# A change to a kernel

A Trainium2 kernel in raw Bass. Each change is traced through the code before it is run; then its result is given, and at the end why.

## The inputs

From the reference program:

~~~python
kernel_name = 'mk_prb_d1_jaxref_r8_4b669b'
~~~

The reference program's inputs, by name, type and shape:

~~~text
L0_attn_x: float32 [16, 512, 128]
L0_attn_W_qkv: float32 [128, 3072]
L0_attn_b_qkv: float32 [3072]
L0_attn_W_out: float32 [1024, 128]
L0_attn_b_out: float32 [128]
L0_ffn_wqkv: float32 [2, 128, 1536]
L0_ffn_q_scale: float32 [2, 64]
L0_ffn_k_scale: float32 [2, 64]
L0_ffn_wo: float32 [2, 512, 128]
L0_ffn_ln_g: float32 [2, 128]
L0_ffn_ln_b: float32 [2, 128]
L0_ffn_w1: float32 [2, 128, 682]
L0_ffn_b1: float32 [2, 682]
L0_ffn_w2: float32 [2, 341, 128]
L0_ffn_b2: float32 [2, 128]
~~~

## The kernel

This version passes the check below. Parts that the changes do not touch are left out, as marked.

~~~python
import itertools
import numpy as np
from contextlib import ExitStack
import concourse.bass as bass
from concourse import mybir
F32 = mybir.dt.float32
F32R = mybir.dt.float32r
BF16 = mybir.dt.bfloat16
ALU = mybir.AluOpType
ACT = mybir.ActivationFunctionType
AX = mybir.AxisListType
BATCH, SEQ, DIM = 16, 512, 128
P = 128
TILES = SEQ // P
HEAD = 64
HEADS = 16
PAIRS = HEADS * HEAD // P
WINDOW = 64
DEPTH = 2
LHEADS = 8
LPAIRS = LHEADS * HEAD // P
INNER = LHEADS * HEAD
HID = int(DIM * 4 * 2 / 3)
HID_CHUNKS = [(c, min(P, HID - c)) for c in range(0, HID, P)]
BAND = P + WINDOW
BLOCK = WINDOW
BLOCKS = SEQ // BLOCK
QK_SCALE = 8.0
EPS = 1e-5
MASK_ROW = 16000.0
MASK_CAUSAL = -5.0
MASK_BAND = -float(2.0 ** 110)
CAUSAL_AT = [0, 512, 1024, 896]
CAUSAL_USES = [(0, 512, [(0, 0)]), (512, 512, [(1, 0), (3, 384)]), (1024, 256, [(2, 0)])]
MAX_USES = [[(0, 0), (1, P)], [(2, 0)], [(3, 0)]]
A_ROUND = [("a_proj", 1), ("a_st", 0), ("a_ot", -1), ("a_max", 1), ("a_out", -1), ("a_pv", 0, 0),
           ("a_neg", 1), ("a_pv", 0, 1)]
F_ROUND = [("f_st", 0), ("f_max", 1), ("f_ot", -1), ("f_pv", 0, 0), ("f_neg", 1), ("f_pv", 0, 1)]
F_FRONT = [("f_q", 0), ("f_k", 0), ("f_v", 0), ("f_q", 1), ("f_qt", 0), ("f_k", 1), ("f_kt", 0), ("f_v", 1),
           ("f_q", 2), ("f_qt", 1), ("f_k", 2), ("f_kt", 1), ("f_v", 2), ("f_q", 3), ("f_qt", 2), ("f_k", 3), ("f_kt", 2),
           ("f_v", 3), ("f_qt", 3), ("f_kt", 3)]
RING = 8
def both(us):
    return [("pe", u, (), (2 * k, 2 * k + 1), ()) for k, u in enumerate(us)]
STEPS = {
# ... lines 46 to 66 left out
    "f_pv": [("pe", 0.64, (), (0,), ()), ("dve", 0.65, (0,), (), (0,))],
    "f_ot": [("pe", 0.46, (), (0,), ()), ("act", 0.62, (0,), (), (0,))],
    "f_wo": [("pe", 3.45, (), (0,), ()), ("dve", 1.45, (0,), (), (0,))],
    "f_mean": [("pe", 0.87, (), (0,), ()), ("act", 1.25, (0,), (), (0,))],
    "f_var": [("pe", 0.9, (), (0,), ()), ("dve", 0.15, (0,), (), (0,)), ("pool", 0.95, (1,), (), ())],
    "f_rep": [("pe", 1.0, (), (0,), ()), ("dve", 0.8, (0,), (), (0,)), ("act", 0.75, (1,), (), ())],
    "f_gate": [("pe", 0.9, (), (k,), ()) for k in range(3)] + [("act", us, (k,), (), (k,)) for k, us in enumerate((2.0, 0.7, 0.6))],
    "f_up": [("pe", 0.9, (), (0,), ()), ("dve", 0.78, (0,), (), (0,))],
    "f_down": [("pe", 2.6, (), (0,), ()), ("dve", 1.55, (0,), (), (0,))],
    "out": [("pe", 1.82, (), (0,), ()), ("dve", 0.75, (0,), (), (0,))]}
TILING = {"a_max": "rows", "a_st": "rows", "f_max": "rows", "f_st": "rows", "a_pv": "columns", "f_pv": "columns"}
CHANGE = 0.09
HOP = {"pe": 0.15, "act": 0.1, "dve": 0.15, "pool": 0.2, "sp": 0.1}
def rounds(steps, pairs, layer=()):
    return [(step[0], *layer, r + step[1], *step[2:]) for r in range(-1, pairs + 1) for step in steps
            if 0 <= r + step[1] < pairs]
def attention_round(r):
    out = []
    for step in A_ROUND:
        task = (step[0], r + step[1], *step[2:])
        if 0 <= task[1] < PAIRS:
            out.append(task)
            if task[0] == "a_proj" and task[1] % 2 == 0:
                out.append(("a_v", task[1] // 2, 0))
            elif task[0] == "a_max" and task[1] % 2 == 0:
                out.append(("a_v", task[1] // 2, 1))
    return out
def layer_tasks(l):
    start = [("norm",), ("f_first",)] if l == 0 else []
    tail = [(kind, l) for kind in ("f_wo", "f_mean", "f_var", "f_rep", "f_gate")] + [("f_up", l, j) for j in range(len(HID_CHUNKS))]
    return start + [(kind, l, t) for kind, t in F_FRONT] + rounds(F_ROUND, LPAIRS, (l,)) + tail + [("f_down", l)] + \
        ([("out",)] if l == DEPTH - 1 else [])
ATTENTION = [("xt",)] + [task for r in range(-1, PAIRS + 1) for task in attention_round(r)]
A_FRONT = ("xt", "a_proj", "a_v", "a_max", "a_neg")
STREAMS = [layer_tasks(0), layer_tasks(1), [task for task in ATTENTION if task[0] in A_FRONT],
           [task for task in ATTENTION if task[0] not in A_FRONT]]
LAST_UP = len(HID_CHUNKS) - 1
def pair_before(i, kind, p, *rest):
    return [(i, (kind, p, *rest), 0) if p >= 0 else (i - 1, (kind, p + PAIRS, *rest), 0)]
def needs(i, task):
    kind, at = task[0], task[1:]
# ... lines 108 to 111 left out
    if kind in ("a_max", "a_st"):
        return [(i, ("a_neg", *at), 99), (i, ("a_proj", *at), 99)] if kind == "a_st" else [(i, ("a_proj", *at), 99)]
    if kind in ("f_neg", "a_neg"):
        return [(i, (kind[:2] + "max", *at), 99)] + (pair_before(i, "a_st", at[0] - 2) if kind == "a_neg" else [])
    if kind in ("a_ot", "f_ot"):
        return [(i, (kind[:2] + "pv", *at, 1), 99)]
    if kind in ("f_qt", "f_kt"):
# ... lines 119 to 124 left out
        if at[1]:
            return [(i, ("f_k", at[0], at[1] - 1), 0)]
        return first + [(i + 1, ("f_k", 0, TILES - 1), 0) if at[0] else (i - 2, ("f_k", 1, TILES - 1), 0)]
    if kind == "f_mean":
        return [(i, ("f_wo", *at), 99), (i + 1, ("f_down", 0), 0) if at[0] else (i - 2, ("f_down", 1), 0)]
    if kind == "f_down":
        return [(i, ("f_up", at[0], LAST_UP), 99)] + ([] if at[0] else [(i - 1, ("f_wo", 1), 0)])
    return {
# ... lines 133 to 137 left out
        "f_k": lambda: [(i, ("f_q", *at), 0)],
        "f_st": lambda: [(i, ("f_neg", *at), 99)],
        "f_wo": lambda: [(i, ("f_ot", at[0], LPAIRS - 1), 99)],
        "f_var": lambda: [(i, ("f_mean", *at), 99)],
        "f_rep": lambda: [(i, ("f_var", *at), 99)],
        "f_gate": lambda: [(i, ("f_rep", *at), 99)],
        "f_up": lambda: [(i, ("f_gate", at[0]), 3 + at[1])],
        "xt": lambda: [(i, ("f_first",), 0), (i - 1, ("a_proj", PAIRS - 1), 1), (i - 1, ("a_v", PAIRS // 2 - 1, 1), 0)],
        "out": lambda: [(i, ("f_down", DEPTH - 1), 99), (i, ("a_out", PAIRS - 1), 99)]}.get(kind, lambda: [])()
def holds(kind, k):
    return {("f_q", 1): [("f_k", 3)], ("f_k", 1): [("f_q", 3)], ("f_q", 2): [("f_k", 5)], ("f_k", 2): [("f_q", 4)],
            ("f_q", 4): [("f_k", 6)], ("f_k", 5): [("f_q", 6)], ("f_q", 6): [("f_qt", 0)], ("f_k", 6): [("f_kt", 0)],
            ("a_st", 3): [("a_pv", 0)], ("f_st", 1): [("f_pv", 0)], ("a_ot", 1): [("a_out", 0)]}.get((kind, k), [])
LAST_OF = {kind: len(steps) - 1 for kind, steps in STEPS.items()}
CLAIMS = {kind: 1 + max((b for *_, claims, _ in steps for b in claims), default=-1) for kind, steps in STEPS.items()}
ON_PE = {kind: sum(us for engine, us, *_ in steps if engine == "pe") for kind, steps in STEPS.items()}
class Course:
    def __init__(self, idle, tiling, engines, slots, used, done, latest, at, before):
        self.tiling = tiling
        self.idle, self.engines, self.slots, self.used = idle, engines, slots, used
        self.done, self.latest, self.at, self.before = done, latest, at, before
# ... lines 159 to 161 left out
        for j, other, k in needs(i, task):
# ... lines 163 to 167 left out
        for k, (engine, us, after, claims, freed) in enumerate(STEPS[task[0]]):
# ... lines 169 to 184 left out
    def after(self, i, task, at, idle, engines, ends, read):
        slots = list(self.slots)
        for slot, t in read:
            slots[slot] = t
        done = {**self.done, (i, task): ends}
        done.pop((i - 3, task), None)
        return Course(idle, TILING.get(task[0]) if ON_PE[task[0]] else self.tiling, engines, slots, self.used + CLAIMS[task[0]], done, {**self.latest, task[0]: ends}, at,
                      (self.before, (i, task)))
# ... lines 193 to 216 left out
        for _, _, course, i, task, at, got in found:
# ... lines 218 to 226 left out
ORDER = least_idle(40, (0.0, 1.4, 1.1, 1.2), 0.2, 0.05)
PLACE = {event: k for k, event in enumerate(ORDER)}
assert len(PLACE) == len(ORDER) == BATCH * sum(len(part) for part in STREAMS)
def earlier(i, task, which):
    for k in range(PLACE[i, task] - 1, -1, -1):
        if which(ORDER[k][1]):
            return ORDER[k]
    return None, None
def before_it(i, task, other):
    return earlier(i, task, lambda t: t == other)[0]
def numbered(marks):
    return [(event, m) for event in ORDER for m in marks.get(event[1][0], ())]
class Signal:
    def __init__(self, sem, marks):
        self.sem = sem
        self.at = {name: k + 1 for k, name in enumerate(numbered(marks))}
    def now(self, i, task, mark):
        return self.at[(i, task), mark]
    def wait(self, engine, i, task, mark):
        if i is not None:
            engine.wait_ge(self.sem, self.now(i, task, mark))
class Ring:
    def __init__(self, banks, filled, read, marks):
        self.banks, self.filled, self.read = banks, filled, read
        n = len(banks)
        self.use = {name: (k % n, k // n + 1) for k, name in enumerate(numbered(marks))}
    def slot(self, i, task, mark):
        return self.use[(i, task), mark][0]
    def bank(self, i, task, mark):
        return self.banks[self.slot(i, task, mark)]
    def wait_filled(self, engine, i, task, mark):
        if i is not None:
            slot, n = self.use[(i, task), mark]
            engine.wait_ge(self.filled[slot], n)
    def wait_read(self, engine, i, task, mark):
        if i is not None:
            slot, n = self.use[(i, task), mark]
            engine.wait_ge(self.read[slot], n)
    def latest(self, i, task, uses):
        last = {}
        for other, mark in uses:
            j = before_it(i, task, other)
            slot, n = self.use[(j, other), mark]
            last[slot] = max(last.get(slot, 0), n)
        return last
    def wait_all_read(self, engine, i, task, uses):
        for slot, n in self.latest(i, task, uses).items():
            engine.wait_ge(self.read[slot], n)
    def claim(self, engine, i, task, mark, after=()):
        return self.claims(engine, i, task, [mark], after)[0]
    def claims(self, engine, i, task, marks, after=()):
        last = self.latest(i, task, after)
        for mark in marks:
            slot, n = self.use[(i, task), mark]
            last[slot] = max(last.get(slot, 0), n - 1)
        for slot, n in last.items():
            if n > 0:
                engine.wait_ge(self.read[slot], n)
        return [self.bank(i, task, mark) for mark in marks]
    def raise_filled(self, ins, i, task, mark):
        ins.then_inc(self.filled[self.slot(i, task, mark)], 1)
    def raise_read(self, ins, i, task, mark):
        ins.then_inc(self.read[self.slot(i, task, mark)], 1)
# ... lines 290 to 297 left out
    scale = base[None, :] ** power[:, None]
    scale = np.concatenate([scale, scale], axis=-1)
# ... lines 300 to 304 left out
def prenorm_attention_and_local_transformer(nc, x, W_qkv, b_qkv, W_out, b_out, wqkv, q_scale, k_scale,
                                            wo, ln_g, ln_b, w1, b1, w2, b2, rope, out):
    ctx = ExitStack()
    with ctx:
        def sb(name, shape, dt=F32):
            return ctx.enter_context(nc.sbuf_tensor(name, shape, dt))
        def sem(name):
            return ctx.enter_context(nc.semaphore(name))
# ... lines 313 to 320 left out
        lng, lnb = sb("lng", [P, DEPTH]), sb("lnb", [P, DEPTH])
# ... lines 322 to 324 left out
        ident = sb("ident", [P, P])
# ... lines 326 to 335 left out
        minus_first = sb("minus_first", [P, P], BF16)
        masked_first = sb("masked_first", [P, P], BF16)
        minus_half = sb("minus_half", [P, LHEADS])
        center = sb("center", [P, P])
        mean_of = sb("mean_of", [P, 2])
        x_res = sb("x_res", [P, TILES, DIM])
        x_rows = sb("x_rows", [P, TILES, DIM])
        xT = [sb(f"xT_{s}", [P, SEQ], F32R) for s in ("hi", "lo")]
        lT = sb("lT", [P, SEQ])
        resid = [sb(f"resid{k}", [P, SEQ + 1]) for k in range(3)]
        yT = sb("yT", [P, SEQ])
        stats = sb("stats", [P, TILES, 6])
        mv = sb("mv", [P, TILES, 2])
        var_eps = sb("var_eps", [P, TILES])
        rstd = sb("rstd", [P, TILES])
        lvar = sb("lvar", [P, TILES])
        lrstd = sb("lrstd", [P, TILES])
        Qa = [sb(f"Qa{b}", [P, SEQ]) for b in range(2)]
        Ka = [sb(f"Ka{b}", [P, SEQ]) for b in range(2)]
# ... lines 355 to 361 left out
        aT = sb("aT", [P, SEQ])[:, :]
# ... lines 363 to 382 left out
        squares, turn_a, turn_b, turned = (scratch[:, k] for k in range(4))
        ff = sb("ff", [P, 3, SEQ])
        gate = [ff[:, j] for j in range(3)]
        squared, centred, scaled = (ff[:, j] for j in range(3))
        out_a = yT[:, :].rearrange("p (t d) -> p t d", t=TILES)
        OfT = Qf
        GLU = sb("GLU", [P, len(HID_CHUNKS), SEQ])
        below = GLU[:, 0, :].bitcast(BF16)[:, 0:SEQ]
        banks = [ctx.enter_context(nc.psum_tensor(f"bank{k}", [P, 512], F32)) for k in range(8)]
        psum = Ring(banks[0:RING], [sem(f"bank{k}_filled") for k in range(RING)],
                    [sem(f"bank{k}_read") for k in range(RING)], dict(
            a_proj="qk", a_v="v", a_neg="m", a_ot="o", a_out="u", f_first="h", f_q="q", f_k="k", f_v="v", f_qt="q", f_kt="k", f_neg="m", f_ot="o",
            f_wo="w", f_mean="c", f_var="v", f_rep="r", f_gate=(0, 1, 2), f_up="a", f_down="w", out="t", xt="x",
            a_max=[(u, j) for u in range(3) for j in range(2)], f_max=[(u, j) for u in range(2) for j in range(2)],
            a_st=[(u, j) for u in range(3) for j in range(2)], f_st=[(0, j) for j in range(2)],
            a_pv="v", f_pv="v"))
        xt_ready = Signal(sem("xt_ready"), dict(xt="x"))
        lt_ready = Signal(sem("lt_ready"), dict(f_rep="h"))
        squares_ready = Signal(sem("squares_ready"), dict(f_q="q", f_k="k"))
        rec_ready = Signal(sem("rec_ready"), dict(a_pv="r", f_pv="r"))
        sums_ready = Signal(sem("sums_ready"), dict(f_q="q", f_k="k"))
        norm_ready = Signal(sem("norm_ready"), dict(norm="saen"))
        rstd_ready = Signal(sem("rstd_ready"), dict(f_var="p", norm="p"))
        clip_ready = Signal(sem("clip_ready"), dict(f_q="q", f_k="k"))
        rnorm_ready = Signal(sem("rnorm_ready"), dict(f_q="q", f_k="k"))
        turned_ready = {"q": Signal(sem("turned_q_ready"), dict(f_q="q")), "k": Signal(sem("turned_k_ready"), dict(f_k="k"))}
        qk_ready = Signal(sem("qk_ready"), dict(f_q="q", f_k="k"))
        x_loaded, x_again, stored = (sem(name) for name in ("x_loaded", "x_again", "stored"))
        params, consts, tables, halved = (sem(name) for name in ("params", "consts", "tables", "halved"))
# ... lines 412 to 417 left out
        HALF = [slice(j * HEAD, (j + 1) * HEAD) for j in range(2)]
        heads = lambda ap: ap.rearrange("p (h d) -> p h d", d=HEAD)
        tiles_of = lambda ap: ap.rearrange("p (t n) -> p t n", t=TILES)
# ... lines 421 to 424 left out
            def load(dst, row, done):
                sp.dma_start(dst, x[row].rearrange("a (t p) d -> p (a t) d", p=P)).then_inc(done, 16)
            def param(dst, src):
                nonlocal count
                sp.dma_start(dst, src, allow_slow_non_contiguous=True).then_inc(params, 16)
                count += 16
            def turn_tables(l):
                hh = HEAD // 2
                for kind in range(4):
                    sp.dma_start(rope_t[:, l, kind, :, :], rope[kind].rearrange("(t p) d -> p t d", p=P)).then_inc(rope_in[l], 16)
                for s, src in enumerate((q_scale, k_scale)):
                    for kind, at, n, frm in ((2 * s, 0, HEAD, 0), (2 * s + 1, 0, hh, hh), (2 * s + 1, hh, hh, 0)):
                        sp.dma_start(scales[:, l, kind, at:at + n],
                                     src[l:l + 1, frm:frm + n].broadcast_to([P, n])).then_inc(rope_in[l], 16)
            def weights(l):
                sp.dma_start(Lwo[l][:, :, :], wo[l].rearrange("(c p) n -> p c n", p=P)).then_inc(whole[l], 16)
                sp.dma_start(Lw1[l][:, :], w1[l]).then_inc(whole[l], 16)
                for j, (c, n) in enumerate(HID_CHUNKS):
                    sp.dma_start(Lw2[l][0:n, j, :], w2[l, c:c + n, :]).then_inc(whole[l], 16)
# ... lines 444 to 489 left out
        def _(pool):
            g = nc.gpsimd
            made = [0]
            def const(ins):
                made[0] += 1
                ins.then_inc(consts, 1)
                pool.wait_ge(consts, made[0])
            def select(m, compare, fill, base, pattern, by_row):
                const(g.affine_select(out=m, in_=m, compare_op=compare, fill=fill, base=base, pattern=pattern,
                                      channel_multiplier=by_row))
            def make_early():
                const(g.memset(ident[:, :], 0.0))
                select(ident[:, :], ALU.not_equal, 1.0, 0, [[-1, P]], 1)
                const(g.memset(minus_half[:, :], -0.5))
                for r in resid:
                    const(g.memset(r[:, :], 0.0))
                assert made[0] == EARLY
            def make_rest():
# ... lines 508 to 538 left out
                    const(g.memset(Va[b][:, :, :, HEAD:HEAD + 1], 1.0))
                for part in Vf:
                    const(g.memset(part[:, :, :, HEAD:HEAD + 1], 1.0))
                const(g.memset(center[:, :], -1.0 / DIM))
                select(center[:, :], ALU.not_equal, 1.0 - 1.0 / DIM, 0, [[-1, P]], 1)
                const(g.memset(mean_of[:, :], 1.0 / DIM))
                for b in range(2):
                    const(g.memset(neg[b][:, :, :], 0.0))
                    select(neg[b][:, :, :].rearrange("p t (j r) -> p (t j) r", j=2), ALU.is_ge, MASK_CAUSAL, 0, [[0, 2 * TILES], [-1, HEAD]], 1)
# ... lines 548 to 551 left out
            for i, task in ORDER:
# ... lines 553 to 555 left out
                if kind == "norm":
                    norm_ready.wait(pool, i, task, "e")
                    g.tensor_tensor(rstd[:, :], var_eps[:, :], minus_half[:, 0:TILES], ALU.pow).then_inc(rstd_ready.sem, 1)
                elif kind == "f_var":
                    psum.wait_read(pool, i, task, "v")
                    g.tensor_tensor(lrstd[:, :], lvar[:, :], minus_half[:, 0:TILES], ALU.pow).then_inc(rstd_ready.sem, 1)
                elif kind in ("f_q", "f_k"):
                    c = kind[2]
                    s = "qk".index(c)
                    j0, t0 = earlier(i, task, lambda t: t[0] in ("f_q", "f_k"))
                    qk_ready.wait(pool, j0, t0, j0 is not None and t0[0][2])
                    sums_ready.wait(pool, i, task, c)
                    g.tensor_scalar(ssc[:, :], ss[s][:, :], 1e-24, None, ALU.max).then_inc(clip_ready.sem, 1)
                    clip_ready.wait(pool, i, task, c)
                    g.tensor_tensor(rnorm[s][:, :], ssc[:, :], minus_half[:, :], ALU.pow).then_inc(rnorm_ready.sem, 1)
                    if c == "k":
                        psum.wait_read(pool, i, task, c)
                        g.tensor_tensor(turned, turn_a, turn_b, ALU.add).then_inc(turned_ready[c].sem, 1)
                    rnorm_ready.wait(pool, i, task, c)
# ... lines 575 to 581 left out
        def _(act):
            a = nc.scalar
            def alone(i, task, mark, dst, src, func=ACT.Copy, **kw):
                psum.wait_filled(act, i, task, mark)
                psum.raise_read(a.activation(dst, src, func, **kw), i, task, mark)
            for i, task in ORDER:
# ... lines 588 to 668 left out
                elif kind in ("f_qt", "f_kt"):
                    _, l, t = task
                    c = kind[2]
                    if i == 0 and l == 1 and t == 0:
                        act.wait_ge(split_lo, WPIECES)
                        act.wait_ge(tables, 4 * DEPTH)
                    j0, t0 = earlier(i, task, lambda t: t == ("f_wo", l))
                    psum.wait_filled(act, j0, t0, "w")
                    alone(i, task, c, (Qf if c == "q" else Kf)[l][:, :, t * P:(t + 1) * P],
                          psum.bank(i, task, c)[:, :].rearrange("p (c n) -> p c n", n=P))
                elif kind == "f_ot":
                    alone(i, task, "o", OfT[task[1]][:, task[2], :], psum.bank(i, task, "o")[:, :])
                elif kind == "f_mean":
                    j0, t0 = earlier(i, task, lambda t: t[0] == "f_up" and t[2] == LAST_UP)
                    psum.wait_read(act, j0, t0, "a")
                    psum.wait_filled(act, i, task, "c")
                    a.activation(centred, psum.bank(i, task, "c")[:, :], ACT.Copy)
                    psum.raise_read(a.activation(squared, psum.bank(i, task, "c")[:, :], ACT.Square), i, task, "c")
                elif kind == "f_rep":
                    l = task[1]
                    if i == 0:
                        act.wait_ge(params, PARAMS)
                    j0, t0 = earlier(i, task, lambda t: t[0] == "f_up" and t[2] == LAST_UP)
                    psum.wait_filled(act, j0, t0, "a")
                    psum.wait_read(act, i, task, "r")
                    a.activation(lT[:, :], scaled, ACT.Identity, bias=lnb[:, l:l + 1]).then_inc(lt_ready.sem, 1)
                elif kind == "f_gate":
                    l = task[1]
                    lt_ready.wait(act, i, ("f_rep", l), "h")
                    for j, (_, m) in enumerate(HID_CHUNKS):
                        psum.wait_filled(act, i, task, j)
                        psum.raise_read(a.activation(gate[j][0:m, :], psum.bank(i, task, j)[0:m, :], ACT.Gelu,
                                                     bias=b1s[0:m, l, 1, j:j + 1]), i, task, j)
        @block.vector
        def _(dve):
            v = nc.vector
            def turned_tables(l):
                dve.wait_ge(rope_in[l], 16 * 10)
                for kind in range(4):
                    v.tensor_tensor(rope_t[:, l, kind], rope_t[:, l, kind],
                                    scales[:, l, kind:kind + 1, :].broadcast_to([P, TILES, HEAD]), ALU.mult).then_inc(tables, 1)
                dve.wait_ge(tables, 4 * (l + 1))
            def token_norm(i, task, src):
# ... lines 712 to 714 left out
                ins.then_inc(norm_ready.sem, 1)
                norm_ready.wait(dve, i, task, "s")
                for t in range(TILES):
                    ins = v.bn_aggr(mv[:, t, :], stats[:, t, :])
                ins.then_inc(norm_ready.sem, 1)
                norm_ready.wait(dve, i, task, "a")
                v.tensor_scalar(var_eps[:, :], mv[:, :, 1], EPS, None, ALU.add).then_inc(norm_ready.sem, 1)
                rstd_ready.wait(dve, i, task, "p")
                for t in range(TILES):
                    ins = v.tensor_scalar(src[:, t, :], src[:, t, :], mv[:, t, 0:1], rstd[:, t:t + 1],
                                          ALU.subtract, ALU.mult)
                ins.then_inc(norm_ready.sem, 1)
            for i, task in ORDER:
                kind = task[0]
                if kind == "norm":
                    dve.wait_ge(x_loaded, 16 * i + 16)
                    psum.wait_filled(dve, before_it(i, task, ("xt",)), ("xt",), "x")
                    token_norm(i, task, x_res)
                elif kind == "xt":
# ... lines 734 to 788 left out
                elif kind in ("f_q", "f_k"):
# ... lines 790 to 797 left out
                    def table(term, a, b):
                        return rope_t[:, l, 2 * s + term, t, a:b].unsqueeze(1).broadcast_to([P, LHEADS, b - a])
# ... lines 800 to 809 left out
                    if c == "q":
                        j0, t0 = earlier(i, task, lambda t: t[0] == "f_k")
                        qk_ready.wait(dve, j0, t0, "k")
                        psum.wait_read(dve, i, task, c)
                        v.tensor_tensor(turned, turn_a, turn_b, ALU.add).then_inc(turned_ready[c].sem, 1)
                elif kind == "f_wo":
                    l = task[1]
                    psum.wait_filled(dve, i, task, "w")
                    bank, src, dst = psum.bank(i, task, "w"), resid[l], resid[2 * l]
                    v.tensor_tensor(dst[HALF[0], 0:SEQ], bank[HALF[0], :], src[HALF[0], 0:SEQ], ALU.add)
                    psum.raise_read(v.tensor_tensor(dst[HALF[1], 1:SEQ + 1], bank[HALF[1], :], src[HALF[1], 1:SEQ + 1],
                                                    ALU.add), i, task, "w")
                elif kind == "f_var":
                    psum.wait_filled(dve, i, task, "v")
                    psum.raise_read(v.tensor_scalar(
                        lvar[:, :], psum.bank(i, task, "v")[:, 0:2 * TILES].rearrange("p (t n) -> p t n", n=2)[:, :, 0],
                        EPS, None, ALU.add), i, task, "v")
                elif kind == "f_rep":
                    l = task[1]
                    if i == 0:
                        dve.wait_ge(params, PARAMS)
                    psum.wait_read(dve, i, ("f_mean", l), "c")
                    psum.wait_filled(dve, i, task, "r")
                    psum.raise_read(v.scalar_tensor_tensor(scaled, centred, lng[:, l:l + 1], psum.bank(i, task, "r")[:, :],
                                                           ALU.mult, ALU.mult), i, task, "r")
                elif kind == "f_up":
                    _, l, j = task
                    m = HID_CHUNKS[j][1]
                    if j == 0:
                        j0, t0 = earlier(i, task, lambda t: t[0] == "f_down")
                        psum.wait_filled(dve, j0, t0, "w")
                    psum.wait_read(dve, i, ("f_gate", l), j)
                    psum.wait_filled(dve, i, task, "a")
                    psum.raise_read(v.scalar_tensor_tensor(GLU[0:m, j, :], psum.bank(i, task, "a")[0:m, :],
# ... lines 844 to 857 left out
                elif kind == "a_out":
                    p = task[1]
                    if p == 0:
                        if i == 0:
                            dve.wait_ge(params, PARAMS)
                        other = ("a_out", PAIRS - 1)
                        psum.wait_read(dve, before_it(i, task, other), other, "u")
                        psum.wait_filled(dve, i, task, "u")
                        psum.raise_read(v.tensor_scalar(aT_sum, psum.bank(i, task, "u")[:, :], bout[:, 0:1], None, ALU.add), i, task, "u")
                    else:
                        other = ("a_out", p - 1)
                        psum.wait_read(dve, before_it(i, task, other), other, "u")
                        if p == PAIRS - 1:
                            psum.wait_filled(dve, before_it(i, task, ("out",)), ("out",), "t")
                        psum.wait_filled(dve, i, task, "u")
                        psum.raise_read(v.tensor_tensor(aT if p == PAIRS - 1 else aT_sum, psum.bank(i, task, "u")[:, :], aT_sum, ALU.add), i, task, "u")
                elif kind == "out":
                    dve.wait_ge(x_again, 16 * i + 16)
                    psum.wait_filled(dve, i, task, "t")
                    psum.raise_read(v.tensor_tensor(out_a, tiles_of(psum.bank(i, task, "t")), x_rows[:, :, :], ALU.add), i,
                                    task, "t")
        @block.tensor
        def _(pe):
            mm = nc.tensor.matmul
            pe.wait_ge(consts, EARLY)
            def product(dst, left, right):
                mm(dst, left[0], right[0], start=True, stop=False)
                mm(dst, left[1], right[0], start=False, stop=False)
                return mm(dst, left[0], right[1], start=False, stop=True)
            def transposes(i, task, mark, src, after=()):
                bank = psum.claim(pe, i, task, mark, after)
                for t in range(TILES):
                    ins = nc.tensor.transpose(bank[:, t * P:(t + 1) * P], src(t), ident[:, :])
                psum.raise_filled(ins, i, task, mark)
            def tile(t):
                return slice(t * P, (t + 1) * P)
            def leading(ap):
                return ap.bitcast(BF16).rearrange("p (n two) -> p n two", two=2)[:, :, 1]
            for i, task in ORDER:
# ... lines 897 to 918 left out
                elif kind == "a_max":
                    p = task[1]
                    psum.wait_all_read(pe, i, task, [(("a_proj", p), m) for m in "qk"])
                    Q, K = leading(Qa[p % 2][:, :]), leading(Ka[p % 2][:, :])
# ... lines 923 to 1015 left out
                elif kind == "f_pv":
# ... lines 1017 to 1021 left out
                    for b in range(BLOCKS):
                        t = b // 2
                        V = (Vf if b % 2 else V_shifted)[l]
# ... lines 1025 to 1058 left out
                elif kind in ("f_qt", "f_kt"):
                    c = kind[2]
                    qk_ready.wait(pe, i, (kind[:3], *task[1:]), c)
                    transposes(i, task, c, lambda t: qkn["qk".index(c)][:, tile(t)])
                elif kind == "f_wo":
# ... lines 1064 to 1067 left out
                    for c in range(LPAIRS):
                        ins = mm(bank[:, :], Lwo[l][:, c, :], OfT[l][:, c, :], start=(c == 0), stop=(c == LPAIRS - 1))
                    psum.raise_filled(ins, i, task, "w")
                elif kind == "f_mean":
                    l = task[1]
                    bank = psum.claim(pe, i, task, "c", [(("f_wo", l), "w")])
                    psum.raise_filled(mm(bank[:, :], center[:, :], resid[2 * l][:, 0:SEQ], start=True, stop=True), i, task, "c")
                elif kind == "f_var":
                    bank = psum.claim(pe, i, task, "v", [(("f_mean", task[1]), "c")])
                    for t in range(TILES):
                        ins = mm(bank[:, 2 * t:2 * t + 2], squared[:, tile(t)], mean_of[:, :], start=True, stop=True)
                    psum.raise_filled(ins, i, task, "v")
                elif kind == "f_rep":
                    rstd_ready.wait(pe, i, ("f_var", task[1]), "p")
                    bank = psum.claim(pe, i, task, "r")
                    for t in range(TILES):
                        ins = mm(bank[:, tile(t)], lrstd[:, t:t + 1].broadcast_to([P, P]), ident[:, :], start=True, stop=True)
                    psum.raise_filled(ins, i, task, "r")
                elif kind == "f_gate":
                    l = task[1]
                    lt_ready.wait(pe, i, ("f_rep", l), "h")
                    for j, (c, m) in enumerate(HID_CHUNKS):
                        bank = psum.claim(pe, i, task, j)
                        psum.raise_filled(mm(bank[0:m, :], Lw1[l][:, HID + c:HID + c + m], lT[:, :], start=True, stop=True), i, task, j)
                elif kind == "f_up":
                    _, l, j = task
# ... lines 1094 to 1100 left out
                        ins = mm(bank[:, :], Lw2[l][0:m, j, :], GLU[0:m, j, :], start=(j == 0), stop=(j == LAST_UP))
                    psum.raise_filled(ins, i, task, "w")
                elif kind == "out":
                    other = ("a_out", PAIRS - 1)
                    psum.wait_read(pe, before_it(i, task, other), other, "u")
                    bank = psum.claim(pe, i, task, "t", [(("f_down", DEPTH - 1), "w")])
                    for t in range(TILES):
                        mm(bank[:, tile(t)], aT[:, tile(t)], ident[:, :], start=True, stop=False)
                        ins = mm(bank[:, tile(t)], yT[:, tile(t)], ident[:, :], start=False, stop=True)
                    psum.raise_filled(ins, i, task, "t")
PARAMS = 16 * (4 + DEPTH * 2 * len(HID_CHUNKS))
CONSTS = 54
HALVED = 16 * 10
WPIECES = 3 * HEADS * HEAD // SEQ
PIECE = 3 * HEADS * HEAD // 2
EARLY = 3 + 3
WHOLE = [16 * (3 - l + len(HID_CHUNKS)) for l in range(DEPTH)]
_INS = ["L0_attn_x", "L0_attn_W_qkv", "L0_attn_b_qkv", "L0_attn_W_out", "L0_attn_b_out", "L0_ffn_wqkv",
        "L0_ffn_q_scale", "L0_ffn_k_scale", "L0_ffn_wo", "L0_ffn_ln_g", "L0_ffn_ln_b", "L0_ffn_w1", "L0_ffn_b1",
        "L0_ffn_w2", "L0_ffn_b2"]
def kernel(**inputs):
# ... lines 1122 to 1127 left out
    for name in _INS:
        a = _np.ascontiguousarray(inputs[name])
        arrays[f"in_{name}"] = a
        args.append(nc.dram_tensor(f"in_{name}", a.shape, _mybir.dt.from_np(a.dtype), kind="ExternalInput").ap())
    rope = rope_tables()
    arrays["in_rope"] = rope
    args.append(nc.dram_tensor("in_rope", rope.shape, _mybir.dt.float32, kind="ExternalInput").ap())
    out = nc.dram_tensor("out_0", (BATCH, SEQ, DIM), _mybir.dt.float32, kind="ExternalOutput").ap()
# ... lines 1136 to 1139 left out
~~~

## The check

Each version is built for the chip and then run in the instruction-level simulator with its race detector on. The run must end, and the outputs must be finite and agree with the reference within bounds. A version can fail by a data race, a semaphore race, a deadlock, NaN or inf, wrong values, a read of memory that it has not written, or a refusal by the build. The simulator fills memory that was never written with NaN and refuses most reads of bytes that still belong to an earlier tile. The race detector takes semaphore waits and drains, with what follows from them, as order. Queue order serves between TensorE's matmuls and transposes, except in the row-tile case below; on another engine it does not order a compute instruction's write after an earlier compute instruction's read, whatever the distance. It also counts as data races, when nothing orders them, two engines on one PSUM bank and 32-partition quadrant, reads included; two matmuls from different row tiles of one tiling mode into one bank and quadrant; and two Pool instructions in which different Q7 cores both read or both write the same 16 partitions, the cores being counted from each operand's start partition. A wait on an engine's compute instruction covers its earlier compute instructions. Most reads of SBUF or PSUM bytes last written under another tensor's name are refused, padding included.

## Change 1, to the kernel above

~~~diff
--- before.py
+++ after.py
@@ -67,13 +67,12 @@
     "f_pv": [("pe", 0.64, (), (0,), ()), ("dve", 0.65, (0,), (), (0,))],
     "f_ot": [("pe", 0.46, (), (0,), ()), ("act", 0.62, (0,), (), (0,))],
     "f_wo": [("pe", 3.45, (), (0,), ()), ("dve", 1.45, (0,), (), (0,))],
-    "f_mean": [("pe", 0.87, (), (0,), ()), ("act", 1.25, (0,), (), (0,))],
-    "f_var": [("pe", 0.9, (), (0,), ()), ("dve", 0.15, (0,), (), (0,)), ("pool", 0.95, (1,), (), ())],
-    "f_rep": [("pe", 1.0, (), (0,), ()), ("dve", 0.8, (0,), (), (0,)), ("act", 0.75, (1,), (), ())],
+    "f_rows": [("pe", 0.46, (), (0,), ()), ("dve", 2.05, (0,), (), ()), ("pool", 1.0, (1,), (), ()), ("dve", 1.4, (2,), (), (0,))],
+    "f_back": [("pe", 0.46, (), (0,), ()), ("act", 0.8, (0,), (), (0,))],
     "f_gate": [("pe", 0.9, (), (k,), ()) for k in range(3)] + [("act", us, (k,), (), (k,)) for k, us in enumerate((2.0, 0.7, 0.6))],
     "f_up": [("pe", 0.9, (), (0,), ()), ("dve", 0.78, (0,), (), (0,))],
     "f_down": [("pe", 2.6, (), (0,), ()), ("dve", 1.55, (0,), (), (0,))],
-    "out": [("pe", 1.82, (), (0,), ()), ("dve", 0.75, (0,), (), (0,))]}
+    "out": [("dve", 0.72, (), (), ()), ("pe", 0.46, (0,), (0,), ()), ("dve", 0.72, (1,), (), (0,))]}
 TILING = {"a_max": "rows", "a_st": "rows", "f_max": "rows", "f_st": "rows", "a_pv": "columns", "f_pv": "columns"}
 CHANGE = 0.09
 HOP = {"pe": 0.15, "act": 0.1, "dve": 0.15, "pool": 0.2, "sp": 0.1}
@@ -93,7 +92,7 @@
     return out
 def layer_tasks(l):
     start = [("norm",), ("f_first",)] if l == 0 else []
-    tail = [(kind, l) for kind in ("f_wo", "f_mean", "f_var", "f_rep", "f_gate")] + [("f_up", l, j) for j in range(len(HID_CHUNKS))]
+    tail = [(kind, l) for kind in ("f_wo", "f_rows", "f_back", "f_gate")] + [("f_up", l, j) for j in range(len(HID_CHUNKS))]
     return start + [(kind, l, t) for kind, t in F_FRONT] + rounds(F_ROUND, LPAIRS, (l,)) + tail + [("f_down", l)] + \
         ([("out",)] if l == DEPTH - 1 else [])
 ATTENTION = [("xt",)] + [task for r in range(-1, PAIRS + 1) for task in attention_round(r)]
@@ -125,7 +124,7 @@
         if at[1]:
             return [(i, ("f_k", at[0], at[1] - 1), 0)]
         return first + [(i + 1, ("f_k", 0, TILES - 1), 0) if at[0] else (i - 2, ("f_k", 1, TILES - 1), 0)]
-    if kind == "f_mean":
+    if kind == "f_rows":
         return [(i, ("f_wo", *at), 99), (i + 1, ("f_down", 0), 0) if at[0] else (i - 2, ("f_down", 1), 0)]
     if kind == "f_down":
         return [(i, ("f_up", at[0], LAST_UP), 99)] + ([] if at[0] else [(i - 1, ("f_wo", 1), 0)])
@@ -138,9 +137,8 @@
         "f_k": lambda: [(i, ("f_q", *at), 0)],
         "f_st": lambda: [(i, ("f_neg", *at), 99)],
         "f_wo": lambda: [(i, ("f_ot", at[0], LPAIRS - 1), 99)],
-        "f_var": lambda: [(i, ("f_mean", *at), 99)],
-        "f_rep": lambda: [(i, ("f_var", *at), 99)],
-        "f_gate": lambda: [(i, ("f_rep", *at), 99)],
+        "f_back": lambda: [(i, ("f_rows", *at), 99)],
+        "f_gate": lambda: [(i, ("f_back", *at), 99)],
         "f_up": lambda: [(i, ("f_gate", at[0]), 3 + at[1])],
         "xt": lambda: [(i, ("f_first",), 0), (i - 1, ("a_proj", PAIRS - 1), 1), (i - 1, ("a_v", PAIRS // 2 - 1, 1), 0)],
         "out": lambda: [(i, ("f_down", DEPTH - 1), 99), (i, ("a_out", PAIRS - 1), 99)]}.get(kind, lambda: [])()
@@ -336,8 +334,6 @@
         minus_first = sb("minus_first", [P, P], BF16)
         masked_first = sb("masked_first", [P, P], BF16)
         minus_half = sb("minus_half", [P, LHEADS])
-        center = sb("center", [P, P])
-        mean_of = sb("mean_of", [P, 2])
         x_res = sb("x_res", [P, TILES, DIM])
         x_rows = sb("x_rows", [P, TILES, DIM])
         xT = [sb(f"xT_{s}", [P, SEQ], F32R) for s in ("hi", "lo")]
@@ -348,6 +344,8 @@
         mv = sb("mv", [P, TILES, 2])
         var_eps = sb("var_eps", [P, TILES])
         rstd = sb("rstd", [P, TILES])
+        lstats = sb("lstats", [P, TILES, 6])
+        lmv = sb("lmv", [P, TILES, 2])
         lvar = sb("lvar", [P, TILES])
         lrstd = sb("lrstd", [P, TILES])
         Qa = [sb(f"Qa{b}", [P, SEQ]) for b in range(2)]
@@ -383,7 +381,7 @@
         squares, turn_a, turn_b, turned = (scratch[:, k] for k in range(4))
         ff = sb("ff", [P, 3, SEQ])
         gate = [ff[:, j] for j in range(3)]
-        squared, centred, scaled = (ff[:, j] for j in range(3))
+        lrows = ff[:, 0].rearrange("p (t d) -> p t d", t=TILES)
         out_a = yT[:, :].rearrange("p (t d) -> p t d", t=TILES)
         OfT = Qf
         GLU = sb("GLU", [P, len(HID_CHUNKS), SEQ])
@@ -392,17 +390,18 @@
         psum = Ring(banks[0:RING], [sem(f"bank{k}_filled") for k in range(RING)],
                     [sem(f"bank{k}_read") for k in range(RING)], dict(
             a_proj="qk", a_v="v", a_neg="m", a_ot="o", a_out="u", f_first="h", f_q="q", f_k="k", f_v="v", f_qt="q", f_kt="k", f_neg="m", f_ot="o",
-            f_wo="w", f_mean="c", f_var="v", f_rep="r", f_gate=(0, 1, 2), f_up="a", f_down="w", out="t", xt="x",
+            f_wo="w", f_rows="c", f_back="h", f_gate=(0, 1, 2), f_up="a", f_down="w", out="t", xt="x",
             a_max=[(u, j) for u in range(3) for j in range(2)], f_max=[(u, j) for u in range(2) for j in range(2)],
             a_st=[(u, j) for u in range(3) for j in range(2)], f_st=[(0, j) for j in range(2)],
             a_pv="v", f_pv="v"))
         xt_ready = Signal(sem("xt_ready"), dict(xt="x"))
-        lt_ready = Signal(sem("lt_ready"), dict(f_rep="h"))
+        rows_ready = Signal(sem("rows_ready"), dict(f_rows="sae"))
+        sum_ready = Signal(sem("sum_ready"), dict(out="y"))
         squares_ready = Signal(sem("squares_ready"), dict(f_q="q", f_k="k"))
         rec_ready = Signal(sem("rec_ready"), dict(a_pv="r", f_pv="r"))
         sums_ready = Signal(sem("sums_ready"), dict(f_q="q", f_k="k"))
         norm_ready = Signal(sem("norm_ready"), dict(norm="saen"))
-        rstd_ready = Signal(sem("rstd_ready"), dict(f_var="p", norm="p"))
+        rstd_ready = Signal(sem("rstd_ready"), dict(f_rows="p", norm="p"))
         clip_ready = Signal(sem("clip_ready"), dict(f_q="q", f_k="k"))
         rnorm_ready = Signal(sem("rnorm_ready"), dict(f_q="q", f_k="k"))
         turned_ready = {"q": Signal(sem("turned_q_ready"), dict(f_q="q")), "k": Signal(sem("turned_k_ready"), dict(f_k="k"))}
@@ -539,9 +538,6 @@
                     const(g.memset(Va[b][:, :, :, HEAD:HEAD + 1], 1.0))
                 for part in Vf:
                     const(g.memset(part[:, :, :, HEAD:HEAD + 1], 1.0))
-                const(g.memset(center[:, :], -1.0 / DIM))
-                select(center[:, :], ALU.not_equal, 1.0 - 1.0 / DIM, 0, [[-1, P]], 1)
-                const(g.memset(mean_of[:, :], 1.0 / DIM))
                 for b in range(2):
                     const(g.memset(neg[b][:, :, :], 0.0))
                     select(neg[b][:, :, :].rearrange("p t (j r) -> p (t j) r", j=2), ALU.is_ge, MASK_CAUSAL, 0, [[0, 2 * TILES], [-1, HEAD]], 1)
@@ -556,8 +552,8 @@
                 if kind == "norm":
                     norm_ready.wait(pool, i, task, "e")
                     g.tensor_tensor(rstd[:, :], var_eps[:, :], minus_half[:, 0:TILES], ALU.pow).then_inc(rstd_ready.sem, 1)
-                elif kind == "f_var":
-                    psum.wait_read(pool, i, task, "v")
+                elif kind == "f_rows":
+                    rows_ready.wait(pool, i, task, "e")
                     g.tensor_tensor(lrstd[:, :], lvar[:, :], minus_half[:, 0:TILES], ALU.pow).then_inc(rstd_ready.sem, 1)
                 elif kind in ("f_q", "f_k"):
                     c = kind[2]
@@ -678,23 +674,17 @@
                           psum.bank(i, task, c)[:, :].rearrange("p (c n) -> p c n", n=P))
                 elif kind == "f_ot":
                     alone(i, task, "o", OfT[task[1]][:, task[2], :], psum.bank(i, task, "o")[:, :])
-                elif kind == "f_mean":
-                    j0, t0 = earlier(i, task, lambda t: t[0] == "f_up" and t[2] == LAST_UP)
-                    psum.wait_read(act, j0, t0, "a")
-                    psum.wait_filled(act, i, task, "c")
-                    a.activation(centred, psum.bank(i, task, "c")[:, :], ACT.Copy)
-                    psum.raise_read(a.activation(squared, psum.bank(i, task, "c")[:, :], ACT.Square), i, task, "c")
-                elif kind == "f_rep":
+                elif kind == "f_back":
                     l = task[1]
                     if i == 0:
                         act.wait_ge(params, PARAMS)
                     j0, t0 = earlier(i, task, lambda t: t[0] == "f_up" and t[2] == LAST_UP)
                     psum.wait_filled(act, j0, t0, "a")
-                    psum.wait_read(act, i, task, "r")
-                    a.activation(lT[:, :], scaled, ACT.Identity, bias=lnb[:, l:l + 1]).then_inc(lt_ready.sem, 1)
+                    alone(i, task, "h", lT[:, :], psum.bank(i, task, "h")[:, :], ACT.Identity, scale=lng[:, l:l + 1], bias=lnb[:, l:l + 1])
                 elif kind == "f_gate":
                     l = task[1]
-                    lt_ready.wait(act, i, ("f_rep", l), "h")
+                    j0, t0 = earlier(i, task, lambda t: t[0] == "f_up" and t[2] == LAST_UP)
+                    psum.wait_read(act, j0, t0, "a")
                     for j, (_, m) in enumerate(HID_CHUNKS):
                         psum.wait_filled(act, i, task, j)
                         psum.raise_read(a.activation(gate[j][0:m, :], psum.bank(i, task, j)[0:m, :], ACT.Gelu,
@@ -724,6 +714,27 @@
                     ins = v.tensor_scalar(src[:, t, :], src[:, t, :], mv[:, t, 0:1], rstd[:, t:t + 1],
                                           ALU.subtract, ALU.mult)
                 ins.then_inc(norm_ready.sem, 1)
+            def token_stats(i, task, mark):
+                bank = tiles_of(psum.bank(i, task, mark)[:, :])
+                j0, t0 = earlier(i, task, lambda t: t[0] == "f_rows")
+                psum.wait_read(dve, j0, t0, "c")
+                psum.wait_filled(dve, i, task, mark)
+                for t in range(TILES):
+                    ins = v.bn_stats(lstats[:, t, :], bank[:, t, :])
+                ins.then_inc(rows_ready.sem, 1)
+                rows_ready.wait(dve, i, task, "s")
+                for t in range(TILES):
+                    ins = v.bn_aggr(lmv[:, t, :], lstats[:, t, :])
+                ins.then_inc(rows_ready.sem, 1)
+                rows_ready.wait(dve, i, task, "a")
+                v.tensor_scalar(lvar[:, :], lmv[:, :, 1], EPS, None, ALU.add).then_inc(rows_ready.sem, 1)
+                j0, t0 = earlier(i, task, lambda t: t[0] == "f_back")
+                psum.wait_filled(dve, j0, t0, "h")
+                rstd_ready.wait(dve, i, task, "p")
+                for t in range(TILES):
+                    ins = v.tensor_scalar(lrows[:, t, :], bank[:, t, :], lmv[:, t, 0:1], lrstd[:, t:t + 1],
+                                          ALU.subtract, ALU.mult)
+                psum.raise_read(ins, i, task, mark)
             for i, task in ORDER:
                 kind = task[0]
                 if kind == "norm":
@@ -819,19 +830,8 @@
                     v.tensor_tensor(dst[HALF[0], 0:SEQ], bank[HALF[0], :], src[HALF[0], 0:SEQ], ALU.add)
                     psum.raise_read(v.tensor_tensor(dst[HALF[1], 1:SEQ + 1], bank[HALF[1], :], src[HALF[1], 1:SEQ + 1],
                                                     ALU.add), i, task, "w")
-                elif kind == "f_var":
-                    psum.wait_filled(dve, i, task, "v")
-                    psum.raise_read(v.tensor_scalar(
-                        lvar[:, :], psum.bank(i, task, "v")[:, 0:2 * TILES].rearrange("p (t n) -> p t n", n=2)[:, :, 0],
-                        EPS, None, ALU.add), i, task, "v")
-                elif kind == "f_rep":
-                    l = task[1]
-                    if i == 0:
-                        dve.wait_ge(params, PARAMS)
-                    psum.wait_read(dve, i, ("f_mean", l), "c")
-                    psum.wait_filled(dve, i, task, "r")
-                    psum.raise_read(v.scalar_tensor_tensor(scaled, centred, lng[:, l:l + 1], psum.bank(i, task, "r")[:, :],
-                                                           ALU.mult, ALU.mult), i, task, "r")
+                elif kind == "f_rows":
+                    token_stats(i, task, "c")
                 elif kind == "f_up":
                     _, l, j = task
                     m = HID_CHUNKS[j][1]
@@ -867,11 +867,14 @@
                     else:
                         other = ("a_out", p - 1)
                         psum.wait_read(dve, before_it(i, task, other), other, "u")
-                        if p == PAIRS - 1:
-                            psum.wait_filled(dve, before_it(i, task, ("out",)), ("out",), "t")
                         psum.wait_filled(dve, i, task, "u")
                         psum.raise_read(v.tensor_tensor(aT if p == PAIRS - 1 else aT_sum, psum.bank(i, task, "u")[:, :], aT_sum, ALU.add), i, task, "u")
                 elif kind == "out":
+                    other = ("a_out", PAIRS - 1)
+                    psum.wait_read(dve, before_it(i, task, other), other, "u")
+                    other = ("f_down", DEPTH - 1)
+                    psum.wait_read(dve, i, other, "w")
+                    v.tensor_tensor(yT[:, :], yT[:, :], aT, ALU.add).then_inc(sum_ready.sem, 1)
                     dve.wait_ge(x_again, 16 * i + 16)
                     psum.wait_filled(dve, i, task, "t")
                     psum.raise_read(v.tensor_tensor(out_a, tiles_of(psum.bank(i, task, "t")), x_rows[:, :, :], ALU.add), i,
@@ -1068,26 +1071,15 @@
                     for c in range(LPAIRS):
                         ins = mm(bank[:, :], Lwo[l][:, c, :], OfT[l][:, c, :], start=(c == 0), stop=(c == LPAIRS - 1))
                     psum.raise_filled(ins, i, task, "w")
-                elif kind == "f_mean":
+                elif kind == "f_rows":
                     l = task[1]
-                    bank = psum.claim(pe, i, task, "c", [(("f_wo", l), "w")])
-                    psum.raise_filled(mm(bank[:, :], center[:, :], resid[2 * l][:, 0:SEQ], start=True, stop=True), i, task, "c")
-                elif kind == "f_var":
-                    bank = psum.claim(pe, i, task, "v", [(("f_mean", task[1]), "c")])
-                    for t in range(TILES):
-                        ins = mm(bank[:, 2 * t:2 * t + 2], squared[:, tile(t)], mean_of[:, :], start=True, stop=True)
-                    psum.raise_filled(ins, i, task, "v")
-                elif kind == "f_rep":
-                    rstd_ready.wait(pe, i, ("f_var", task[1]), "p")
-                    bank = psum.claim(pe, i, task, "r")
-                    for t in range(TILES):
-                        ins = mm(bank[:, tile(t)], lrstd[:, t:t + 1].broadcast_to([P, P]), ident[:, :], start=True, stop=True)
-                    psum.raise_filled(ins, i, task, "r")
+                    transposes(i, task, "c", lambda t: resid[2 * l][:, tile(t)], [(("f_wo", l), "w")])
+                elif kind == "f_back":
+                    transposes(i, task, "h", lambda t: lrows[:, t, :], [(("f_rows", task[1]), "c")])
                 elif kind == "f_gate":
                     l = task[1]
-                    lt_ready.wait(pe, i, ("f_rep", l), "h")
                     for j, (c, m) in enumerate(HID_CHUNKS):
-                        bank = psum.claim(pe, i, task, j)
+                        bank = psum.claim(pe, i, task, j, [(("f_back", l), "h")])
                         psum.raise_filled(mm(bank[0:m, :], Lw1[l][:, HID + c:HID + c + m], lT[:, :], start=True, stop=True), i, task, j)
                 elif kind == "f_up":
                     _, l, j = task
@@ -1101,15 +1093,10 @@
                         ins = mm(bank[:, :], Lw2[l][0:m, j, :], GLU[0:m, j, :], start=(j == 0), stop=(j == LAST_UP))
                     psum.raise_filled(ins, i, task, "w")
                 elif kind == "out":
-                    other = ("a_out", PAIRS - 1)
-                    psum.wait_read(pe, before_it(i, task, other), other, "u")
-                    bank = psum.claim(pe, i, task, "t", [(("f_down", DEPTH - 1), "w")])
-                    for t in range(TILES):
-                        mm(bank[:, tile(t)], aT[:, tile(t)], ident[:, :], start=True, stop=False)
-                        ins = mm(bank[:, tile(t)], yT[:, tile(t)], ident[:, :], start=False, stop=True)
-                    psum.raise_filled(ins, i, task, "t")
+                    sum_ready.wait(pe, i, task, "y")
+                    transposes(i, task, "t", lambda t: yT[:, tile(t)])
 PARAMS = 16 * (4 + DEPTH * 2 * len(HID_CHUNKS))
-CONSTS = 54
+CONSTS = 51
 HALVED = 16 * 10
 WPIECES = 3 * HEADS * HEAD // SEQ
 PIECE = 3 * HEADS * HEAD // 2
~~~

### Trace

1. The diff, in order.
   - `STEPS`, `layer_tasks`, `needs`: `f_mean`, `f_var` and `f_rep` become `f_rows` (one bank) and `f_back` (one bank). `out` becomes DVE, PE, DVE.
   - Buffers: `center` and `mean_of` go, `lstats` and `lmv` come, and `lrows` is a view of `ff[:, 0]`, the bytes of `gate[0]`.
   - Ring marks: `f_rows="c"`, `f_back="h"`. Signals: `lt_ready` goes, `rows_ready` ("sae") and `sum_ready` ("y") come, and `rstd_ready` counts `f_rows`.
   - Pool: three constants go, and `lrstd` now follows `rows_ready` "e".
   - ACT: `f_back` writes `lT` with `lng` and `lnb`, and `f_gate` gains the `f_up` wait.
   - DVE: `token_stats` is added, `out` adds `aT` into `yT`, and `a_out` loses a wait.
   - PE: transposes replace the statistics matmuls and the accumulating `out`. `CONSTS` is 51.

2. Counts. The removed Pool lines are memset, select, memset: three `const` calls, 54 - 3 = 51. `EARLY` stays 6, since ident's two, `minus_half` and three `resid` make six. `token_stats` increments `rows_ready` three times: for the first `f_rows` s, a, e = 1, 2, 3, for the second 4, 5, 6, for the last of 32 they are 94, 95, 96. Pool gives one `rstd_ready` per `f_rows` and per `norm`, matching the marks. `out` gives one `sum_ready`, 1 to 16. The counts agree. Per partition 520 bytes go and 128 come, so space shrinks.

3. Order of the tail tasks. `f_rows(i,1)` needs `f_down(i+1,0)`, and `f_rows(i,0)` needs `f_down(i-2,1)`. By stream order too, the sequence is (0,0), (1,0), (0,1), (2,0), (1,1) and so on, ending (14,1), (15,1), with each `f_down` before the next `f_rows`. No two tails overlap, so one `lrows`, `lT` and `lmv` is enough if the waits hold.

4. Inside `token_stats`: does DVE read its own results unguarded? The Trainium skill (VectorE, on DRAIN) says the flush does not make a same-engine read-after-write safe. Here `lstats` is read after `rows_ready.wait(... "s")`, `lmv` after "a", and `lrstd` after `rstd_ready` "p". Pool reads `lvar` after "e". Each read has its wait.

5. Writes over the previous trip's reads. `lstats` and `lmv` were read by the last `f_rows`; `psum.wait_read(dve, j0, t0, "c")` stands before `bn_stats`, and that read increment hangs on the last `tensor_scalar`. `lvar` was read by Pool, whose "p" DVE awaited last trip. Pool rewrites `lrstd` after the new "e", a DVE instruction behind the old readers. For the first trip `earlier` gives None and the waits return, with nothing earlier to protect. Closed.

6. `lrows` over `gate[0]`: can the DVE write meet the old DVE read in `f_up` j = 0? `f_wo`'s wait alone might precede that `f_up`. However, `f_down` lies between. PE's `f_down` reads `GLU`, written by that same `f_up` instruction; its claim lines are left out but untouched, and they had to order those writes. DVE's `f_rows` waits for "c" filled, a PE instruction behind the `f_down` matmuls. The earlier `f_up` is therefore complete. The old PE readers of `lrows` are covered by `psum.wait_filled(dve, j0, t0, "h")`. The suspicion ends at those two filled waits.

7. `gate` writes by ACT. The old `f_mean` wait for `f_up`'s last "a" read is gone; it now stands at the top of `f_gate`, before the Gelu writes. `f_back` on ACT in between writes only `lT`. ACT's filled "h" also shows that PE has read `lrows`, and PE's claim in `f_back` waited for `f_rows` "c" read. Both the overwrite and the write-write pair are ordered.

8. `lT`. ACT overwrites it after the previous `f_up` LAST_UP filled "a"; earlier PE readers come before that. PE's `f_gate` reads it after `[(("f_back", l), "h")]`, whose read increment is attached to the activation that writes `lT`. `f_up` follows on PE. Nothing replaced `lt_ready` incompletely in the printed lines.

9. The removed DVE `params` wait. `f_up` and `f_down` may read biases on DVE. For i = 0, ACT waits `params >= PARAMS` in `f_back`, then runs `f_gate`; DVE's `f_up` waits for `f_gate`'s read. The DMA order follows through ACT. `a_out` p = 0 has its own wait. `lng` on ACT follows the same `params` wait.

10. Values. `f_rows` transposes `resid[2 * l][:, tile(t)]`, 128 channels by 128 tokens, from a 513-column buffer; columns 0 to 511 are those used before, column 0 of the lower half being zeroed by the memset. Rows are tokens, so `bn_stats` over 128 free elements is the channel norm. After transposing back, channels are partitions, where `scale=lng[:, l:l+1]` and `bias=lnb` are [P,1] operands in SBUF, legal for ACTIVATE as scale * in + bias. `tensor_scalar` takes one PSUM input, the scalars being in SBUF. Four fp32 transposes fill 512 columns, one bank, and none accumulates.

11. `out`. DVE waits for `a_out` 7 "u" and `f_down` 1 "w" before `yT += aT`, so both inputs are complete. The in-place add uses identical access patterns. PE waits for "y" and then transposes `yT`. The later write to `out_a`, the same bytes as `yT`, follows filled "t", which implies both the PE reads and the add. The result is (y + a) transposed plus x, as before up to rounding.

12. The wait removed from `a_out` p = 7 protected PE's read of `aT`. PE no longer reads it; DVE's add does. Could `out(i-1)` sit between `a_out(i,6)` and `a_out(i,7)`, escaping the p - 1 wait? Even then DVE itself waited for "t" inside `out(i-1)`, behind "y". The add has ended. That `out(i-1)` precedes `a_out(i,7)` rests on the left-out part of `needs`, which the diff leaves alone.

13. Cycles and banks. PE, ACT, DVE and Pool walk `ORDER`; in `f_rows` the chain is PE, DVE e, Pool p, DVE, and in `out` it is DVE y, PE, DVE. Every other wait on an event in the changed lines names the same event or an earlier one. The "c" bank is held across the Pool trip, but its next claim waits for the read count n - 1, so no foreign engine touches it. How `trial` treats a task that begins on DVE is in left-out lines; its printed loop head takes the engine from the tuple.

14. Forecast: no fault is found on any printed path. The riskiest new access is the DVE write of `lrows` over `gate[0]`, closed by `psum.wait_filled(dve, i, task, mark)` behind `f_down`, together with the "h" wait. The version should pass.

Verdict before the run: it passes the check (chance of passing: 88 in 100).

### Result

The version passed the check. It also gave the right result on a Trainium2 chip.

## Why change 1 passed

A near version deadlocked:

~~~text
DeadlockException: Deadlock detected!
simulate(): machine quiescent with 20 timeline(s) still parked — deadlock:
  core 0 I-10747: parked on SemWait { wait: SyncWait { sync_type: semaphore, id: 107, ant_name: Some("bank7_filled"), wait_mode: sem_ge_imm, wait_value: Some(28), wait_reg: None }, receive_overhead_ns: 7 }
  core 0 I-122: parked on SemWait { wait: SyncWait { sync_type: semaphore, id: 101, ant_name: Some("bank1_filled"), wait_mode: sem_ge_imm, wait_value: Some(30), wait_reg: None }, receive_overhead_ns: 0 }
[cut]
~~~

From that version to this one:

~~~diff
--- before.py
+++ after.py
@@ -396,5 +396,5 @@
             a_pv="v", f_pv="v"))
         xt_ready = Signal(sem("xt_ready"), dict(xt="x"))
-        rows_ready = Signal(sem("rows_ready"), dict(f_rows="saen"))
+        rows_ready = Signal(sem("rows_ready"), dict(f_rows="sae"))
         sum_ready = Signal(sem("sum_ready"), dict(out="y"))
         squares_ready = Signal(sem("squares_ready"), dict(f_q="q", f_k="k"))
@@ -718,5 +718,5 @@
                 bank = tiles_of(psum.bank(i, task, mark)[:, :])
                 j0, t0 = earlier(i, task, lambda t: t[0] == "f_rows")
-                rows_ready.wait(dve, j0, t0, "n")
+                psum.wait_read(dve, j0, t0, "c")
                 psum.wait_filled(dve, i, task, mark)
                 for t in range(TILES):
@@ -735,5 +735,5 @@
                     ins = v.tensor_scalar(lrows[:, t, :], bank[:, t, :], lmv[:, t, 0:1], lrstd[:, t:t + 1],
                                           ALU.subtract, ALU.mult)
-                ins.then_inc(rows_ready.sem, 1)
+                psum.raise_read(ins, i, task, mark)
             for i, task in ORDER:
                 kind = task[0]
@@ -1076,6 +1076,5 @@
                     transposes(i, task, "c", lambda t: resid[2 * l][:, tile(t)], [(("f_wo", l), "w")])
                 elif kind == "f_back":
-                    rows_ready.wait(pe, i, ("f_rows", task[1]), "n")
-                    transposes(i, task, "h", lambda t: lrows[:, t, :])
+                    transposes(i, task, "h", lambda t: lrows[:, t, :], [(("f_rows", task[1]), "c")])
                 elif kind == "f_gate":
                     l = task[1]
~~~

Every numbered use of a bank in `Ring` needs one `filled` and one `read` increment, because `claims` waits on `read[slot]` for n - 1 and `wait_filled` on `filled[slot]` for n. The Pool trip makes `f_rows` easy to break: its bank is read by `bn_stats` and again by the four `tensor_scalar` instructions, and only after the last of them may it be released. `psum.raise_read(ins, i, task, mark)` on that last `tensor_scalar` releases it after both reads and keeps the slot's count whole. `f_back` then gets its order from the same increment through `[(("f_rows", task[1]), "c")]`.

The near version kept `f_rows="c"` in the ring, so PE claimed and filled the bank, but the last instruction had `ins.then_inc(rows_ready.sem, 1)` in place of the read increment. The read count of the slot that `f_rows` used stays one short, so the next claim of that slot, which waits for n - 1 reads, cannot be met. Waits that need the full count can then no longer be met, and PE likely stops at such a claim. The message prints the consequence: waits for `bank7_filled` 28 and `bank1_filled` 30, fills that never come. The parked PE wait is not in the printed part, so that link is likely. The rule comes from the kernel's own `Ring` code, and the message agrees with it.

The trace in hindsight. Step 13 decided it, with step 5: the next claim of the "c" bank waits for n - 1 reads, and the increment hangs on the last `tensor_scalar`. The trace did not count one `raise_read` per ring mark, and its last step ranked `lrows` over `gate[0]` above this.

Step 3 is false in "No two tails overlap". The code's `tail` begins with `f_wo`, and `f_down(i, 0)` needs `f_wo(i-1, 1)` first, while `f_rows(i-1, 1)` needs `f_down(i, 0)`, so those tails do overlap. Only the spans from `f_rows` to `f_down` are disjoint, which is what `lrows`, `lT` and `lmv` need.

Steps 6, 12 and 13 leaned on left-out lines of the `f_down` claim, `needs` and `trial`. The pass settles them for this version's `ORDER`.

To carry over. When a task's last reader of a ring bank is moved or its signal replaced, check that each ring mark still gets exactly one read increment, on the last reader or on a later compute instruction or drain of its engine, since every later claim of that slot counts on it.
